# A change to a kernel

A Trainium2 kernel in Tile for eight cores. Each change is traced through the code before it is run; then its result is given, and at the end why.

## The inputs

From the reference program:

~~~python
kernel_name = 'mk_hybrid_d1_jaxref_r8_59172a'
~~~

The reference program's inputs, by name, type and shape, before any split over the cores:

~~~text
L0_attn_a_x: bfloat16 [8, 512, 128]
L0_attn_a_Wq: bfloat16 [128, 128]
L0_attn_a_bq: bfloat16 [128]
L0_attn_a_Wk: bfloat16 [128, 128]
L0_attn_a_bk: bfloat16 [128]
L0_attn_a_Wv: bfloat16 [128, 128]
L0_attn_a_bv: bfloat16 [128]
L0_attn_a_Wo: bfloat16 [128, 128]
L0_attn_a_bo: bfloat16 [128]
L0_attn_a_rel_emb: bfloat16 [32, 16]
L0_attn_b_Wq: bfloat16 [128, 128]
L0_attn_b_bq: bfloat16 [128]
L0_attn_b_Wk: bfloat16 [128, 128]
L0_attn_b_bk: bfloat16 [128]
L0_attn_b_Wv: bfloat16 [128, 128]
L0_attn_b_bv: bfloat16 [128]
L0_attn_b_Wp: bfloat16 [128, 128]
L0_attn_b_bp: bfloat16 [128]
L0_ffn_gate_w: bfloat16 [128, 8]
L0_ffn_gate_b: bfloat16 [8]
L0_ffn_w1: bfloat16 [8, 128, 512]
L0_ffn_b1: bfloat16 [8, 512]
L0_ffn_w2: bfloat16 [8, 512, 128]
L0_ffn_b2: bfloat16 [8, 128]
L0_ffn_ws1: bfloat16 [128, 512]
L0_ffn_bs1: bfloat16 [512]
L0_ffn_ws2: bfloat16 [512, 128]
L0_ffn_bs2: bfloat16 [128]
~~~

## The kernel

This version passes the check below.

~~~python
import math
import ml_dtypes
import numpy as np
from concourse import bass, mybir
AF = mybir.ActivationFunctionType
ALU = mybir.AluOpType
AX = mybir.AxisListType
F32 = mybir.dt.float32
BF16 = mybir.dt.bfloat16
P = 128
NB = 4
H = 16
EPS = 1e-5
MASK = -30000.0
SHIFT = 76.0
SCALE = 8 ** (-0.5)
SUM_MIN = math.exp(-60.0)
BIAS_MAX = 12.0
SUM_MAX = 1e37
def input_shard_spec():
    return {"L0_attn_a_x": (("core_a", "core_b", "hbm"), None, None)}
def _consts():
    bf = ml_dtypes.bfloat16
    ident = np.eye(P, dtype=np.float32)
    e = np.zeros((P, 512), np.float32)
    for g in range(4):
        for j in range(4):
            for dd in range(8):
                e[(4 * g + j) * 8 + dd, g * 128 + j * 32 + 1 + dd] = 1.0
                e[(4 * g + j) * 8 + dd, g * 128 + j * 32 + 9 + dd] = -1.0
    r = np.arange(P)
    maskr = np.where(r[:, None] + r[None, :] >= 127, 0.0, MASK)
    hm = (r[:, None] // 32 == np.arange(4)[None, :]).astype(np.float32)
    rows = np.stack([r % 32 == 17, r % 32 == 0], axis=1).astype(np.float32)
    c1 = np.concatenate([ident, e, ident[:, ::-1]], axis=1).astype(bf)
    c2 = np.concatenate([hm, rows, maskr, -ident, -2 * ident], axis=1).astype(bf)
    n = np.arange(384) - 127
    npos = np.maximum(n, 0)
    large = 16 + (
        np.log(np.maximum(npos, 1).astype(np.float32) / np.float32(16))
        / np.float32(math.log(8.0))
        * np.float32(16)
    ).astype(np.int32)
    large = np.minimum(large, 31)
    bucket = np.where(npos < 16, npos, large)
    oh = np.zeros((33, 384 + 512), np.float32)
    oh[bucket, np.arange(384)] += 1.0
    oh[31, 0:384] -= 1.0
    oh[32, 0:384] = np.where(n >= 0, 0.0, MASK)
    for g in range(4):
        for j in range(4):
            oh[4 * g + j, 384 + g * 128 + 32 * j + 17] = 1.0
    return c1, c2, oh.astype(bf)
def kernel(tc, ins, outs):
    nc = tc.nc
    out = outs[0]
    I = {k.replace("L0_", ""): v for k, v in ins.items()}
    c1_np, c2_np, oh_np = _consts()
    c1_d = nc.inline_tensor(c1_np, name="c1_const")
    c2_d = nc.inline_tensor(c2_np, name="c2_const")
    oh_d = nc.inline_tensor(oh_np, name="oh_const")
    fd = nc.dram_tensor("bias_scratch", [16, 384], BF16)
    fx = nc.dram_tensor("bias_exp_scratch", [16, 384], BF16)
    from contextlib import ExitStack
    with ExitStack() as st:
        cp = st.enter_context(tc.sbuf_pool(name="cpool", bufs=1))
        wk = st.enter_context(tc.sbuf_pool(name="wk", bufs=3))
        xp = st.enter_context(tc.sbuf_pool(name="xp", bufs=5))
        ptp = st.enter_context(tc.sbuf_pool(name="ptp", bufs=2))
        big = st.enter_context(tc.psum_pool(name="big", bufs=2))
        fpool = st.enter_context(tc.psum_pool(name="fpool", bufs=2))
        bpool = st.enter_context(tc.psum_pool(name="bpool", bufs=2))
        def fr():
            return fpool.tile([P, 512], F32, tag="fr", name="fr")
        def bk():
            return bpool.tile([P, 512], F32, tag="bk", name="bk")
        main = ExitStack()
        main.enter_context(tc.block(schedule_with_timeline_sim=True))
        x_sb = cp.tile([P, NB, P], BF16, name="x_sb")
        nc.sync.dma_start(out=x_sb[:], in_=I["attn_a_x"][:, :, :].rearrange("o (b p) d -> p (o b) d", p=P))
        rel = cp.tile([33, 16], BF16, name="rel")
        nc.sync.dma_start(out=rel[0:32, :], in_=I["attn_a_rel_emb"][:, :])
        oh = cp.tile([33, 896], BF16, name="oh")
        nc.sync.dma_start(out=oh[:], in_=oh_d[:, :])
        wa = cp.tile([P, 4, P], BF16, name="wa")
        bqc = cp.tile([P, 2], BF16, name="bqc")
        nc.sync.dma_start(out=wa[:, 1, :], in_=I["attn_a_Wk"][:, :])
        c1 = cp.tile([P, 768], BF16, name="c1")
        nc.sync.dma_start(out=c1[:], in_=c1_d[:, :])
        nc.sync.dma_start(out=wa[:, 0, :], in_=I["attn_a_Wq"][:, :])
        c2 = cp.tile([P, 390], BF16, name="c2")
        nc.sync.dma_start(out=c2[:], in_=c2_d[:, :])
        nc.sync.dma_start(out=bqc[:, 0:1], in_=I["attn_a_bq"][:].unsqueeze(1))
        nc.sync.dma_start(out=wa[:, 2, :], in_=I["attn_a_Wv"][:, :])
        ident = c1[:, 0:P]
        flip = c1[:, 640:768]
        hm = c2[:, 0:4]
        row17 = c2[:, 4:5]
        row0 = c2[:, 5:6]
        maskr = c2[:, 6:134]
        nid1 = c2[:, 134:262]
        nid2 = c2[:, 262:390]
        bvc = cp.tile([P, 2], BF16, name="bvc")
        bo = cp.tile([1, 2, P], BF16, name="bo")
        nhalf = cp.tile([P, 1], F32, name="nhalf")
        nc.gpsimd.memset(nhalf[:], -0.5)
        nc.vector.memset(rel[32:33, :], 0.5 / SCALE)
        ones = cp.tile([1, P], BF16, name="ones")
        nc.vector.memset(ones[:], 1.0)
        onesc = cp.tile([P, 1], BF16, name="onesc")
        nc.vector.memset(onesc[:], 1.0)
        junk = cp.tile([1, 8], F32, name="junk")
        nc.vector.memset(junk[:], 0.0)
        nc.scalar.activation(out=junk[:], in_=junk[:], func=AF.Exp)
        zero = cp.tile([P, 1], BF16, name="zero")
        nc.vector.memset(zero[:], 0.0)
        qbd = [cp.tile([P, 4, 4, P], BF16, name=f"qbd{i}") for i in range(NB)]
        for i in (3,):
            nc.scalar.copy(out=qbd[i][:].rearrange("p g j q -> p (g j q)"), in_=zero[:].to_broadcast([P, 2048]))
        xn0 = [xp.tile([P, P], BF16, tag="xn", name="xn") for b in range(NB)]
        mv4 = cp.tile([P, NB, 2], F32, name="mv4")
        def first_norm():
            for b in range(NB):
                stt = wk.tile([P, 6], F32, tag="stt", name="stt")
                nc.vector.bn_stats(out=stt[:], in_=x_sb[:, b, :])
                nc.vector.bn_aggr(out=mv4[:, b, :], in_=stt[:])
            ve4 = cp.tile([P, NB], F32, name="ve4")
            rs4 = cp.tile([P, NB], F32, name="rs4")
            ve = nc.vector.tensor_scalar(out=ve4[:].unsqueeze(2), in0=mv4[:, :, 1:2], scalar1=EPS, scalar2=None, op0=ALU.add)
            for h in (slice(0, 2), slice(2, 4)):
                pw = nc.gpsimd.tensor_tensor(out=rs4[:, h], in0=ve4[:, h], in1=nhalf[:].to_broadcast([P, 2]), op=ALU.pow)
            for b in range(NB):
                nc.vector.tensor_scalar(
                    out=xn0[b][:], in0=x_sb[:, b, :], scalar1=mv4[:, b, 0:1], scalar2=rs4[:, b : b + 1], op0=ALU.subtract, op1=ALU.mult
                )
            return ve, pw
        nc.gpsimd.memset(qbd[0][:], 0.0)
        ve, pw = first_norm()
        ps = bk()
        nc.tensor.matmul(ps[0:16, 0:384], rel[:], oh[:, 0:384], start=True, stop=True)
        fe = cp.tile([16, 384], BF16, name="fe")
        nc.scalar.mul(fe[:], ps[0:16, 0:384], 2.0 * SCALE)
        nc.sync.dma_start(out=fd[:, :], in_=fe[:])
        fex = cp.tile([16, 384], BF16, name="fex")
        nc.scalar.activation(out=fex[:], in_=ps[0:16, 0:384], func=AF.Exp, scale=SCALE)
        tb = cp.tile([P, H, 2, P], BF16, name="tb")
        base = fd[:, :]
        for hh in range(2):
            src = bass.AP(base.tensor, hh * 8 * 384, [[1, P], [384, 8], [1, 2 * P]])
            nc.sync.dma_start(out=tb[:, 8 * hh : 8 * hh + 8, :, :].rearrange("p h t q -> p h (t q)"), in_=src)
        nc.sync.dma_start(out=fx[:, :], in_=fex[:])
        etb = cp.tile([P, H, P], BF16, name="etb")
        src = bass.AP(fx[:, :].tensor, P, [[1, P], [384, H], [1, P]])
        nc.sync.dma_start(out=etb[:], in_=src)
        nc.sync.dma_start(out=wa[:, 3, :], in_=I["attn_a_Wo"][:, :])
        with tc.issue_after(ve.ins):
            bmx = cp.tile([16, 1], F32, name="bmx")
            nc.vector.reduce_max(out=bmx[:], in_=ps[0:16, 0:384], axis=AX.X)
            cvec = cp.tile([16, 1], BF16, name="cvec")
            nc.vector.tensor_scalar(
                out=cvec[:], in0=bmx[:], scalar1=2.0 * SCALE, scalar2=-2.0 * SHIFT, op0=ALU.mult, op1=ALU.add
            )
            bok = cp.tile([16, 1], F32, name="bok")
            nc.vector.tensor_scalar(out=bok[:], in0=bmx[:], scalar1=BIAS_MAX / SCALE, scalar2=None, op0=ALU.is_le)
        kb_ = cp.tile([P, 2, 4], F32, name="kb_")
        qbias = cp.tile([P, 2, 2, 4], F32, name="qbias")
        ps = bk()
        for g in range(4):
            nc.tensor.matmul(ps[:, g : g + 1], oh[0:16, 384 + g * P : 384 + g * P + P], cvec[:], start=True, stop=True)
        nc.vector.tensor_tensor(out=kb_[:, 0, :], in0=ps[:, 0:4], in1=row0.to_broadcast([P, 4]), op=ALU.add)
        def q_bias(l):
            ps = bk()
            for g in range(4):
                nc.tensor.matmul(ps[:, g : g + 1], c1[:, P + g * P : 2 * P + g * P], bqc[:, l : l + 1], start=True, stop=True)
            nc.vector.tensor_copy(out=qbias[:, l, 1, :], in_=ps[:, 0:4])
            nc.vector.tensor_tensor(out=qbias[:, l, 0, :], in0=ps[:, 0:4], in1=row17.to_broadcast([P, 4]), op=ALU.add)
        wqk = cp.tile([P, 2, 2, 512], BF16, name="wqk")
        wv = cp.tile([P, 2, P], BF16, name="wv")
        wo = cp.tile([P, 2, P], BF16, name="wo")
        def keep_warm(mm, n):
            with tc.issue_after(mm.ins):
                ps = bk()
                for _ in range(n):
                    nc.tensor.matmul(ps[:, 0:P], ident, c1[:, 0:P], start=True, stop=True)
        for i in (1, 0):
            ps = fr()
            mm = nc.tensor.matmul(ps[:], wa[:, i, :], c1[:, P:640], start=True, stop=True)
            nc.scalar.copy(out=wqk[:, 0, i, :], in_=ps[:])
        ps = fr()
        nc.tensor.matmul(ps[:, 0:P], wa[:, 2, :], ident, start=True, stop=True)
        nc.scalar.copy(out=wv[:, 0, :], in_=ps[:, 0:P])
        q_bias(0)
        vaug = []
        for l in range(2):
            row = []
            for b in range(NB):
                v = cp.tile([P, H, 9], BF16, name=f"vaug{l}{b}")
                nc.vector.memset(v[:, :, 8:9], 1.0)
                row.append(v)
            vaug.append(row)
        kbd = []
        for l in range(2):
            t = cp.tile([P, 4, 4, NB], BF16, name=f"kbd{l}")
            nc.vector.memset(t[:], 0.0)
            kbd.append(t)
        bm = []
        for i in range(2):
            t = cp.tile([P, 4, P], BF16, name=f"bm{i}")
            nc.vector.memset(t[:], 0.0)
            bm.append(t)
        nc.vector.memset(qbd[1][:], 0.0)
        with tc.issue_after(pw.ins):
            nc.gpsimd.memset(qbd[2][:], 0.0)
        chk = cp.tile([P, 2, NB, H], F32, name="chk")
        w1 = cp.tile([P, 9, 512], BF16, name="w1")
        w1b = cp.tile([P, 9, 512], BF16, name="w1b")
        gw = cp.tile([P, 2, 8], BF16, name="gw")
        w2 = cp.tile([P, 9, 4, P], BF16, name="w2")
        b2 = cp.tile([P, P], BF16, name="b2")
        wb = cp.tile([P, 4, P], BF16, name="wb")
        w1a = cp.tile([P, 9, 512], BF16, name="w1a")
        gf = cp.tile([P, 8], F32, name="gf")
        gh = cp.tile([P, 8], BF16, name="gh")
        gl = cp.tile([P, 8], BF16, name="gl")
        bvf = cp.tile([P, 2], F32, name="bvf")
        xnm, cpad = [], []
        def later_loads():
            nc.sync.dma_start(out=bvc[:, 0:1], in_=I["attn_a_bv"][:].unsqueeze(1))
            nc.sync.dma_start(out=bo[:, 0, :], in_=I["attn_a_bo"][:].unsqueeze(0))
            nc.sync.dma_start(out=bvc[:, 1:2], in_=I["attn_b_bv"][:].unsqueeze(1))
            nc.sync.dma_start(out=bo[:, 1, :], in_=I["attn_b_bp"][:].unsqueeze(0))
            nc.sync.dma_start(out=bqc[:, 1:2], in_=I["attn_b_bq"][:].unsqueeze(1))
            N = P - 1
            nc.gpsimd.memset(w1b[96:P, :, :], 0.0)
            nc.gpsimd.memset(gw[96:P, 1, :], 0.0)
            nc.sync.dma_start(out=w1[0:N, 8, :], in_=I["ffn_ws1"][0:N, :])
            nc.sync.dma_start(out=w1[N:P, 8, :], in_=I["ffn_bs1"][:].unsqueeze(0))
            nc.sync.dma_start(out=w1b[0:N, 8, :], in_=I["ffn_ws1"][N, :].partition_broadcast(N))
            nc.sync.dma_start(out=w1[0:N, 0:8, :], in_=I["ffn_w1"][:, 0:N, :].rearrange("e d h -> d e h"))
            nc.sync.dma_start(out=w1[N:P, 0:8, :], in_=I["ffn_b1"][:, :].unsqueeze(0))
            nc.sync.dma_start(out=w1b[0:N, 0:8, :], in_=I["ffn_w1"][:, N, :].partition_broadcast(N))
            nc.sync.dma_start(out=gw[0:N, 0, :], in_=I["ffn_gate_w"][0:N, :])
            nc.sync.dma_start(out=gw[N:P, 0, :], in_=I["ffn_gate_b"][:].unsqueeze(0))
            nc.sync.dma_start(out=gw[0:N, 1, :], in_=I["ffn_gate_w"][N, :].partition_broadcast(N))
            nc.sync.dma_start(out=w2[:, 8, :, :], in_=I["ffn_ws2"][:, :].rearrange("(p c) d -> p c d", c=4))
            nc.sync.dma_start(out=w2[:, 0:8, :, :], in_=I["ffn_w2"][:, :, :].rearrange("e (p c) d -> p e c d", c=4))
            nc.gpsimd.memset(b2[:], 0.0)
            nc.sync.dma_start(out=b2[0:8, :], in_=I["ffn_b2"][:, :])
            nc.sync.dma_start(out=b2[8:9, :], in_=I["ffn_bs2"][:].unsqueeze(0))
            for i, w in enumerate(["Wq", "Wk", "Wv", "Wp"]):
                nc.sync.dma_start(out=wb[:, i, :], in_=I["attn_b_" + w][:, :])
            for b in range(NB):
                t = cp.tile([P, P], BF16, name=f"xnm{b}")
                nc.gpsimd.memset(t[:, 127:128], 1.0)
                xnm.append(t)
            for b in range(NB):
                t = cp.tile([P, P], BF16, name=f"cpad{b}")
                nc.gpsimd.memset(t[:], 0.0)
                nc.gpsimd.memset(t[:, 8:9], 1.0)
                cpad.append(t)
        def gate_weights():
            nc.gpsimd.tensor_tensor(out=gf[:], in0=gw[:, 0, :], in1=gw[:, 1, :], op=ALU.subtract)
            nc.gpsimd.tensor_copy(out=gh[:], in_=gf[:])
            nc.gpsimd.tensor_tensor(out=gl[:], in0=gf[:], in1=gh[:], op=ALU.subtract)
        def expert_weights(es):
            for e in es:
                nc.vector.tensor_tensor(out=w1a[:, e, :], in0=w1[:, e, :], in1=w1b[:, e, :], op=ALU.subtract)
        def layer_b_weights():
            nc.gpsimd.memset(wqk[:, 1, :, :], 0.0)
            for i in range(2):
                dst = wqk[:, 1, i, :].rearrange("p (h c) -> p h c", c=32)
                src = wb[:, i, :].rearrange("p (h c) -> p h c", c=8)
                nc.gpsimd.tensor_copy(out=dst[:, :, 1:9], in_=src)
                nc.gpsimd.tensor_scalar(out=dst[:, :, 9:17], in0=src, scalar1=-1.0, scalar2=None, op0=ALU.mult)
            nc.gpsimd.tensor_copy(out=wv[:, 1, :], in_=wb[:, 2, :])
            nc.gpsimd.tensor_copy(out=wo[:, 1, :], in_=wb[:, 3, :])
            q_bias(1)
            nc.vector.tensor_copy(out=kb_[:, 1, :], in_=row0.to_broadcast([P, 4]))
            nc.vector.scalar_tensor_tensor(
                out=kb_[:, 1, :], in0=row17.to_broadcast([P, 4]), scalar=-2.0 * SHIFT, in1=kb_[:, 1, :], op0=ALU.mult, op1=ALU.add
            )
        def layernorm(x_ap, out_ap, width):
            stt = wk.tile([P, 6], F32, tag="stt", name="stt")
            nc.vector.bn_stats(out=stt[:], in_=x_ap)
            mv = wk.tile([P, 2], F32, tag="mv", name="mv")
            nc.vector.bn_aggr(out=mv[:], in_=stt[:])
            ve = wk.tile([P, 1], F32, tag="ve", name="ve")
            nc.vector.tensor_scalar(out=ve[:], in0=mv[:, 1:2], scalar1=EPS, scalar2=None, op0=ALU.add)
            rs = wk.tile([P, 1], F32, tag="rs", name="rs")
            ins = nc.gpsimd.tensor_tensor(out=rs[:], in0=ve[:], in1=nhalf[:], op=ALU.pow)
            nc.vector.tensor_scalar(
                out=out_ap, in0=x_ap[:, 0:width], scalar1=mv[:, 0:1], scalar2=rs[:], op0=ALU.subtract, op1=ALU.mult
            )
            return ins
        def transpose_to(dst, src, pool, tag, perm=None, add=None, act=False):
            pt = pool.tile([P, P], BF16, tag=tag, name="tp")
            nc.tensor.transpose(pt[:], src, ident if perm is None else perm)
            if act:
                nc.scalar.copy(out=dst, in_=pt[:])
            elif add is None:
                nc.vector.tensor_copy(out=dst, in_=pt[:])
            else:
                nc.vector.tensor_scalar(out=dst, in0=pt[:], scalar1=add, scalar2=None, op0=ALU.add)
        class Attention:
            def __init__(self, l, xs, xouts, exact):
                self.l, self.xs, self.xouts, self.exact = l, xs, xouts, exact
                self.xn, self.xnT, self.kT, self.qT, self.qp, self.qd, self.pts = {}, {}, {}, {}, {}, {}, {}
            def is_exact(self, qb):
                return self.exact or (self.l == 0 and qb == 0)
            def ln(self, qb):
                self.xn[qb] = xp.tile([P, P], BF16, tag="xn", name="xn")
                return layernorm(self.xs[qb], self.xn[qb][:], P)
            def kv(self, qb, act=False, pool=None):
                l = self.l
                xnT = self.xnT[qb] = xp.tile([P, P], BF16, tag="xnT", name="xnT")
                pool, tag = (fpool, "fr") if pool is None else pool
                transpose_to(xnT[:], self.xn[qb][:], pool, tag, flip, act=act)
            def kv2(self, qb, act=False, vact=False, ps=None, ps2=None, values=True):
                l, xnT = self.l, self.xnT[qb]
                ps = fr() if ps is None else ps
                for g in range(4):
                    nc.tensor.matmul(ps[:, g * P : (g + 1) * P], wqk[:, l, 1, g * P : (g + 1) * P], xnT[:], start=True, stop=True)
                kT = self.kT[qb] = cp.tile([P, 4, P], BF16, name=f"kT{qb}", tag=f"kT{l}{qb}")
                self.add_rows(kT, ps, kb_[:, l, :], act)
                if values:
                    self.v(qb, vact, ps2)
                if not self.exact:
                    ks = wk.tile([P, 4, 1], BF16, tag="ks", name="ks")
                    nc.vector.reduce_max(out=ks[:], in_=kT[:], axis=AX.X)
                    nc.vector.tensor_tensor(
                        out=kbd[l][:, :, :, qb : qb + 1],
                        in0=ks[:].unsqueeze(2).to_broadcast([P, 4, 4, 1]),
                        in1=hm.unsqueeze(1).unsqueeze(3).to_broadcast([P, 4, 4, 1]),
                        op=ALU.mult,
                    )
            def v(self, qb, act=False, ps=None):
                ps = fr() if ps is None else ps
                nc.tensor.matmul(ps[:, 0:P], self.xnT[qb][:], wv[:, self.l, :], start=True, stop=True)
                (nc.scalar.copy if act else nc.vector.tensor_copy)(
                    out=vaug[self.l][qb][:, :, 0:8], in_=ps[:, 0:P].rearrange("p (h c) -> p h c", c=8)
                )
            def add_rows(self, out, ps, rows, act):
                if act:
                    for g in range(4):
                        nc.scalar.activation(
                            out=out[:, g, :], in_=ps[:, g * P : (g + 1) * P], func=AF.Identity, bias=rows[:, g : g + 1]
                        )
                else:
                    nc.vector.tensor_tensor(
                        out=out[:],
                        in0=ps[:].rearrange("p (g q) -> p g q", g=4),
                        in1=rows.unsqueeze(2).to_broadcast([P, 4, P]),
                        op=ALU.add,
                    )
            def by_head(self, qb, qT, act=False):
                qd = self.qd[qb]
                done = []
                for j in range(4):
                    rows = slice(32 * j, 32 * j + 32)
                    if act and j == 2:
                        nc.scalar.copy(out=qd[rows, :, j, :], in_=qT[rows, :, :])
                        continue
                    eng = nc.vector if j < 2 and (self.l == 0 or qb == 3) else nc.gpsimd
                    done.append(eng.tensor_copy(out=qd[rows, :, j, :], in_=qT[rows, :, :]))
                return done[1], done[-1]
            def q(self, qb, act=False, pq=None):
                l, nk, exact = self.l, qb + 1, self.is_exact(qb)
                xnT = self.xnT[qb]
                pq = fr() if pq is None else pq
                for g in range(4):
                    mm = nc.tensor.matmul(
                        pq[:, g * P : (g + 1) * P], wqk[:, l, 0, g * P : (g + 1) * P], xnT[:, ::-1], start=True, stop=True
                    )
                qT = self.qT[qb] = wk.tile([P, 4, P], BF16, tag="qT", name="qT")
                self.add_rows(qT, pq, qbias[:, l, 1 if exact else 0, :], act)
                if not exact:
                    qp = self.qp[qb] = wk.tile([P, 4, P], BF16, tag="qp", name="qp")
                    nc.vector.tensor_scalar(out=qp[:], in0=qT[:], scalar1=0.0, scalar2=None, op0=ALU.max)
                return mm
            def q2(self, qb):
                l, nk, exact, qT = self.l, qb + 1, self.is_exact(qb), self.qT[qb]
                qd = self.qd[qb] = qbd[qb]
                bmt = bm[qb % 2]
                bmv = bmt[:].rearrange("p g (j c) -> p g j c", c=32)
                if exact:
                    self.by_head(qb, qT)
                    um = wk.tile([P, 4, 4, NB], BF16, tag="um", name="um")
                    for g in range(4):
                        for kb in range(nk):
                            bp = bk()
                            adds = self.band(g, kb, qb, True)
                            if adds is not None:
                                nc.tensor.matmul(bp[:], ident, adds, start=True, stop=False)
                            for j in range(4):
                                nc.tensor.matmul(
                                    bp[:, j * P : (j + 1) * P],
                                    qd[:, g, j, :],
                                    self.kT[kb][:, g, :],
                                    start=adds is None,
                                    stop=adds is None or j == 3,
                                )
                            nc.vector.reduce_max(
                                out=um[:, g, :, kb : kb + 1], in_=bp[:].rearrange("p (j k) -> p j k", j=4), axis=AX.X
                            )
                    nc.vector.reduce_max(out=bmv[:, :, :, 0:1], in_=um[:, :, :, 0:nk], axis=AX.X)
                else:
                    qp = self.qp[qb]
                    pb = fr()
                    pbv = pb[:, 0:64].rearrange("p (g j s) -> p g j s", g=4, j=4)
                    for g in range(4):
                        mm = nc.tensor.matmul(pb[:, g * 16 : g * 16 + 16], qp[:, g, :], kbd[l][:, g, :, :], start=True, stop=True)
                    nc.vector.reduce_max(out=bmv[:, :, :, 0:1], in_=pbv[:, :, :, 0:nk], axis=AX.X)
                    return mm
            def q3(self, qb, act=False):
                exact, qT, bmt = self.is_exact(qb), self.qT[qb], bm[qb % 2]
                pn = fr()
                for g in range(4):
                    nc.tensor.matmul(pn[:, g * P : (g + 1) * P], bmt[:, g, :], nid1 if exact else nid2, start=True, stop=True)
                nc.vector.tensor_tensor(out=qT[:], in0=pn[:].rearrange("p (g q) -> p g q", g=4), in1=qT[:], op=ALU.add)
                return self.by_head(qb, qT, act)
            def fronts(self, *qbs):
                for step in (self.ln, self.kv, self.kv2, self.q, self.q2, self.q3):
                    for qb in qbs:
                        step(qb)
            def pairs(self, qb):
                us = [(g, kb) for g in range(4) for kb in range(qb + 1)]
                if self.l == 0 and qb == 1:
                    us.sort(key=lambda u: u[1])
                return [us[i : i + 2] for i in range(0, len(us), 2)]
            def band(self, g, kb, qb, adds):
                if self.l == 0:
                    return tb[:, 4 * g : 4 * g + 4, qb - kb, :] if kb == qb or (adds and kb == qb - 1) else None
                return maskr.unsqueeze(1).to_broadcast([P, 4, P]) if adds and kb == qb else None
            def score(self, qb):
                l = self.l
                qd = self.qd[qb]
                self.pts[qb] = {}
                for i, units in enumerate(self.pairs(qb)):
                    bp = big.tile([P, 2, 512], F32, tag="big", name="st")
                    for u, (g, kb) in enumerate(units):
                        adds = self.band(g, kb, qb, self.exact)
                        if adds is not None:
                            nc.tensor.matmul(bp[:, u, :], ident, adds, start=True, stop=False)
                        nc.tensor.matmul(bp[:, u, :], self.kT[kb][:, g, :], qd[:, g, :, :], start=adds is None, stop=True)
                    pt = ptp.tile([P, 2, 4, P], BF16, tag=f"pt{i}", name=f"pt{i}")
                    nc.scalar.activation(
                        out=pt[:].rearrange("p u j q -> p u (j q)"), in_=bp[:], func=AF.Exp, scale=0.5 if l == 0 else 0.5 * SCALE
                    )
                    for u, (g, kb) in enumerate(units):
                        self.pts[qb][(g, kb)] = pt[:, u, :, :]
                        if l == 0 and not self.exact and kb == qb - 1:
                            nc.gpsimd.tensor_tensor(
                                out=pt[:, u, :, :], in0=pt[:, u, :, :], in1=etb[:, 4 * g : 4 * g + 4, :], op=ALU.mult
                            )
                        if l == 1 and not self.exact and kb == qb:
                            nc.gpsimd.affine_select(
                                out=pt[:, u, :, :],
                                in_=pt[:, u, :, :],
                                pattern=[[0, 4], [1, P]],
                                compare_op=ALU.is_ge,
                                fill=0.0,
                                base=-127,
                                channel_multiplier=1,
                            )
            def back(self, qb):
                l, nk = self.l, qb + 1
                po = bk()
                for g in range(4):
                    for j in range(4):
                        h = 4 * g + j
                        for kb in range(nk):
                            nc.tensor.matmul(
                                po[:, h * 9 : h * 9 + 9],
                                self.pts[qb][(g, kb)][:, j, :],
                                vaug[l][kb][:, h, :],
                                start=kb == 0,
                                stop=kb == qb,
                            )
                pov = po[:, 0:144].rearrange("p (h c) -> p h c", c=9)
                sums = chk[:, l, qb, :].unsqueeze(2)
                nc.vector.tensor_scalar(out=sums, in0=pov[:, :, 8:9], scalar1=1e-30, scalar2=None, op0=ALU.max)
                rc = wk.tile([P, H, 1], F32, tag="rc", name="rc")
                nc.vector.reciprocal(out=rc[:], in_=sums)
                ao = wk.tile([P, P], BF16, tag="ao", name="ao")
                nc.vector.tensor_tensor(
                    out=ao[:].rearrange("p (h c) -> p h c", c=8), in0=pov[:, :, 0:8], in1=rc[:].to_broadcast([P, H, 8]), op=ALU.mult
                )
                aoT = wk.tile([P, P], BF16, tag="aoT", name="aoT")
                transpose_to(aoT[:], ao[:], bpool, "bk", add=bvf[:, l : l + 1])
                py = bk()
                nc.tensor.matmul(py[:, 0:P], ones, bo[:, l, :], start=True, stop=False)
                nc.tensor.matmul(py[:, 0:P], aoT[:], wo[:, l, :], start=False, stop=True)
                nc.vector.tensor_tensor(out=self.xouts[qb], in0=py[:, 0:P], in1=self.xs[qb], op=ALU.add)
        class Moe:
            PAIRS = [(0, 1), (2, 3), (4, 5), (6, 7), (8,)]
            def __init__(self, b, xs, xouts):
                self.b, self.x, self.xout = b, xs[b], xouts[b]
            def front(self):
                b = self.b
                self.xnT = xnT = wk.tile([P, P], BF16, tag="xnTm", name="xnTm")
                layernorm(self.x, xnm[b][:, 0:127], 127)
                transpose_to(xnT[:], xnm[b][:], fpool, "fr")
                pl = fr()
                nc.tensor.matmul(pl[:, 0:8], xnT[:], gh[:], start=True, stop=False)
                nc.tensor.matmul(pl[:, 0:8], xnT[:], gl[:], start=False, stop=True)
                lg = wk.tile([P, 8], F32, tag="lg", name="lg")
                nc.vector.tensor_copy(out=lg[:], in_=pl[:, 0:8])
                mx = wk.tile([P, 8], F32, tag="mx", name="mx")
                nc.vector.max(out=mx[:], in_=lg[:])
                d = wk.tile([P, 1], F32, tag="d", name="d")
                nc.vector.tensor_tensor(out=d[:], in0=mx[:, 0:1], in1=mx[:, 1:2], op=ALU.subtract)
                v = wk.tile([P, 8], F32, tag="v", name="v")
                nc.vector.tensor_scalar(out=v[:], in0=lg[:], scalar1=mx[:, 1:2], scalar2=0.5, op0=ALU.is_ge, op1=ALU.mult)
                u = wk.tile([P, 8], F32, tag="u", name="u")
                nc.vector.scalar_tensor_tensor(
                    out=u[:], in0=lg[:], scalar=mx[:, 0:1], in1=v[:], op0=ALU.is_ge, op1=ALU.subtract
                )
                self.route = u, v, d
                self.acc = self.x
                self.todo = []
            def gates(self):
                b = self.b
                u, v, d = self.route
                th = wk.tile([P, 1], F32, tag="th", name="th")
                nc.scalar.activation(out=th[:], in_=d[:], func=AF.Tanh, scale=0.5)
                c = self.c = wk.tile([P, 8], F32, tag="c", name="c")
                nc.vector.scalar_tensor_tensor(out=c[:], in0=u[:], scalar=th[:], in1=v[:], op0=ALU.mult, op1=ALU.add)
            def bias(self):
                b = self.b
                nc.vector.tensor_copy(out=cpad[b][:, 0:8], in_=self.c[:])
                cT = self.cT = wk.tile([P, P], BF16, tag="cT", name="cT")
                transpose_to(cT[:], cpad[b][:], fpool, "fr")
            def experts(self, i):
                es = self.PAIRS[i]
                n = len(es)
                hp = big.tile([P, 2, 4, P], F32, tag="big", name="hp")
                for k, e in enumerate(es):
                    for ch in range(4):
                        nc.tensor.matmul(hp[:, k, ch, :], w1a[:, e, ch::4], self.xnT[:], start=True, stop=True)
                hs = wk.tile([P, 2, 4, P], BF16, tag="hs", name="hs")
                nc.scalar.activation(out=hs[:, 0:n, :, :], in_=hp[:, 0:n, :, :], func=AF.Gelu)
                if i == 0:
                    self.gates()
                if i == 2:
                    self.bias()
                self.todo.append((es, hs))
                if i > 0:
                    self.second()
                if i == 4:
                    self.second()
            def second(self):
                es, hs = self.todo.pop(0)
                py = bk()
                for k, e in enumerate(es):
                    o = py[:, k * P : (k + 1) * P]
                    for ch in range(4):
                        nc.tensor.matmul(o, hs[:, k, ch, :], w2[:, e, ch, :], start=ch == 0, stop=(ch == 3 and e != 8))
                    if e == 8:
                        nc.tensor.matmul(o, self.cT[:], b2[:], start=False, stop=True)
                for k, e in enumerate(es):
                    o = py[:, k * P : (k + 1) * P]
                    if e == 8:
                        nc.vector.tensor_tensor(out=self.xout, in0=o, in1=self.acc, op=ALU.add)
                    else:
                        acc = wk.tile([P, P], F32, tag="acc", name="acc")
                        nc.vector.scalar_tensor_tensor(
                            out=acc[:], in0=o, scalar=self.c[:, e : e + 1], in1=self.acc, op0=ALU.mult, op1=ALU.add
                        )
                        self.acc = acc[:]
        xs0 = [x_sb[:, b, :] for b in range(NB)]
        def blocks(name):
            ts = [cp.tile([P, P], F32, name=f"{name}{b}") for b in range(NB)]
            return [t[:] for t in ts]
        x1, x2, x3 = blocks("x1_"), blocks("x2_"), blocks("x3_")
        PIECES = [(0, 1), (2,), (3,)]
        mine = [cp.tile([P, len(bs) * P + (2 if i == 0 else 0)], BF16, name=f"mine{i}") for i, bs in enumerate(PIECES)]
        every = [cp.tile([P, 8, len(bs) * P + (2 if i == 0 else 0)], BF16, name=f"every{i}") for i, bs in enumerate(PIECES)]
        xo = [mine[i][:, k * P : (k + 1) * P] for i, bs in enumerate(PIECES) for k in range(len(bs))]
        flag = cp.tile([1, 1], mybir.dt.int32, name="flag")
        def check():
            flat = chk[:].rearrange("p l b h -> p (l b h)")
            lo = wk.tile([P, 1], F32, tag="lo", name="lo")
            hi = wk.tile([P, 1], F32, tag="hi", name="hi")
            nc.vector.tensor_reduce(out=lo[:], in_=flat, axis=AX.X, op=ALU.min)
            nc.vector.tensor_reduce(out=hi[:], in_=flat, axis=AX.X, op=ALU.max)
            nc.vector.tensor_scalar(out=hi[:], in0=hi[:], scalar1=SUM_MAX, scalar2=None, op0=ALU.is_le)
            nc.vector.scalar_tensor_tensor(out=lo[:], in0=lo[:], scalar=SUM_MIN, in1=hi[:], op0=ALU.is_ge, op1=ALU.mult)
            nc.vector.tensor_tensor(out=lo[0:16, :], in0=lo[0:16, :], in1=bok[:], op=ALU.mult)
            nc.vector.tensor_scalar(
                out=mine[0][:, 2 * P : 2 * P + 2], in0=lo[:].to_broadcast([P, 2]), scalar1=1.0, scalar2=None, op0=ALU.is_lt
            )
        def read_flag():
            bad = wk.tile([P, 1], F32, tag="bad", name="bad")
            nc.vector.reduce_max(out=bad[:], in_=every[0][:, :, 2 * P : 2 * P + 1], axis=AX.XY)
            badb = wk.tile([P, 1], BF16, tag="badb", name="badb")
            nc.vector.tensor_copy(out=badb[:], in_=bad[:])
            ps = bk()
            nc.tensor.matmul(ps[0:1, 0:1], badb[:], onesc[:], start=True, stop=True)
            nc.vector.tensor_copy(out=flag[:], in_=ps[0:1, 0:1])
        def gather(i):
            with tc.collective(replica_groups=[list(range(8))], shared_outs=[every[i][:]], sems=1) as cc:
                (recv,) = cc.sems
                inc = cc.remote_dma_broadcast_einops(every[i][:], mine[i][:], remote_sem=recv, repeat="R p f -> S p R f")
                cc.wait_inc(recv, inc, acquire=[every[i][:]])
            for k, b in enumerate(PIECES[i]):
                nc.sync.dma_start(
                    out=out[:, b * P : (b + 1) * P, :].rearrange("r p d -> p r d"), in_=every[i][:, :, k * P : (k + 1) * P]
                )
        def body(exact, first):
            A = Attention(0, xs0, x1, exact)
            M = [Moe(b, x1, x2) for b in range(NB)]
            B = Attention(1, x2, x3, exact)
            N = [Moe(b, x3, xo) for b in range(NB)]
            if first:
                A.xn = dict(enumerate(xn0))
                with tc.issue_after(pw.ins):
                    later_loads()
            else:
                for qb in range(NB):
                    A.ln(qb)
            A.kv(0, True)
            A.kv(1, True)
            t0 = big.tile([P, 2, 512], F32, tag="big", name="t0")
            t1 = big.tile([P, 2, 512], F32, tag="big", name="t1")
            A.kv2(0, False, True, t0[:, 0, :], fr())
            A.kv2(1, True, True, t1[:, 0, :], fr())
            mm = A.q(1, True, bk())
            A.kv(2, False, (bpool, "bk"))
            A.kv2(2, False, False, t0[:, 1, :], values=False)
            mm = A.q(2, True, t1[:, 1, :])
            if first:
                keep_warm(mm, 24)
            mm = A.q2(1)
            dv, pl = A.q3(1, act=True)
            if first:
                with tc.issue_after(dv.ins):
                    nc.vector.tensor_copy(out=bvf[:], in_=bvc[:])
                    ps = bk()
                    nc.tensor.matmul(ps[:, 0:P], wa[:, 3, :], ident, start=True, stop=True)
                    nc.vector.tensor_copy(out=wo[:, 0, :], in_=ps[:, 0:P])
            A.q2(2)
            A.score(1)
            A.q3(2)
            A.v(2)
            A.score(2)
            A.kv(3)
            A.kv2(3)
            A.q(3)
            A.q2(3)
            A.q3(3)
            A.back(1)
            A.q(0)
            A.score(3)
            A.q2(0)
            dv, pl = A.q3(0)
            A.back(2)
            A.score(0)
            if first:
                with tc.issue_after(dv.ins), tc.issue_after(pl.ins):
                    gate_weights()
                    expert_weights([0, 1, 2, 3])
                    layer_b_weights()
            M[1].front()
            A.back(3)
            A.back(0)
            M[1].experts(0)
            M[0].front()
            for i in range(1, 5):
                if first and 0 < i < 4:
                    with tc.issue_after(dv.ins):
                        expert_weights(Moe.PAIRS[i + 1])
                M[1].experts(i)
            M[0].experts(0)
            B.ln(1)
            M[0].experts(1)
            B.kv(1)
            B.kv2(1)
            M[2].front()
            M[0].experts(2)
            B.q(1)
            M[0].experts(3)
            M[0].experts(4)
            M[2].experts(0)
            B.ln(0)
            M[2].experts(1)
            B.kv(0)
            B.kv2(0)
            M[3].front()
            M[2].experts(2)
            B.q(0)
            M[2].experts(3)
            B.q2(0)
            B.q2(1)
            M[2].experts(4)
            B.q3(0)
            B.q3(1)
            M[3].experts(0)
            B.ln(2)
            M[3].experts(1)
            B.kv(2)
            B.kv2(2)
            M[3].experts(2)
            B.q(2)
            M[3].experts(3)
            B.q2(2)
            M[3].experts(4)
            B.q3(2)
            B.fronts(3)
            B.score(0)
            B.score(1)
            B.back(0)
            B.score(2)
            B.back(1)
            N[0].front()
            B.score(3)
            B.back(2)
            N[0].experts(0)
            B.back(3)
            if not exact:
                check()
            N[1].front()
            for b in range(NB):
                for i in range(0 if b else 1, 5):
                    N[b].experts(i)
                    if i == 1 and b + 2 < NB:
                        N[b + 2].front()
                if b:
                    gather(b - 1)
                if b == 1 and not exact:
                    read_flag()
        engines = {mybir.EngineType.Activation, mybir.EngineType.SP}
        with tc.manual_schedule(engines=engines):
            body(False, True)
        main.close()
        redo = nc.values_load(flag[0:1, 0:1], min_val=0, max_val=P)
        with tc.If(redo > 0):
            with tc.manual_schedule(engines=engines):
                body(True, False)
~~~

## The check

Each version is built for the chip and then run in the instruction-level simulator with its race detector on. The run must end, and the outputs must be finite and agree with the reference within bounds. A version can fail by a data race, a semaphore race, a deadlock, NaN or inf, wrong values, a read of memory that it has not written, or a refusal by the build. The simulator fills memory that was never written with NaN and refuses most reads of bytes that still belong to an earlier tile. Tile gives a tile its slot at its first write; tiles of one tag take their slots in the order in which the code first writes them, while other ready work may be reordered; a deadlock over slots is found when the kernel is built.

## Change 1, to the kernel above

~~~diff
--- before.py
+++ after.py
@@ -279,7 +279,7 @@
             nc.vector.scalar_tensor_tensor(
                 out=kb_[:, 1, :], in0=row17.to_broadcast([P, 4]), scalar=-2.0 * SHIFT, in1=kb_[:, 1, :], op0=ALU.mult, op1=ALU.add
             )
-        def layernorm(x_ap, out_ap, width):
+        def layernorm(x_ap, out_ap, width, eng=None):
             stt = wk.tile([P, 6], F32, tag="stt", name="stt")
             nc.vector.bn_stats(out=stt[:], in_=x_ap)
             mv = wk.tile([P, 2], F32, tag="mv", name="mv")
@@ -288,7 +288,7 @@
             nc.vector.tensor_scalar(out=ve[:], in0=mv[:, 1:2], scalar1=EPS, scalar2=None, op0=ALU.add)
             rs = wk.tile([P, 1], F32, tag="rs", name="rs")
             ins = nc.gpsimd.tensor_tensor(out=rs[:], in0=ve[:], in1=nhalf[:], op=ALU.pow)
-            nc.vector.tensor_scalar(
+            (eng or nc.vector).tensor_scalar(
                 out=out_ap, in0=x_ap[:, 0:width], scalar1=mv[:, 0:1], scalar2=rs[:], op0=ALU.subtract, op1=ALU.mult
             )
             return ins
@@ -309,7 +309,9 @@
                 return self.exact or (self.l == 0 and qb == 0)
             def ln(self, qb):
                 self.xn[qb] = xp.tile([P, P], BF16, tag="xn", name="xn")
-                return layernorm(self.xs[qb], self.xn[qb][:], P)
+                return layernorm(self.xs[qb], self.xn[qb][:], P, nc.gpsimd if self.spare(qb) else None)
+            def spare(self, qb):
+                return self.l == 1 and qb < 2
             def kv(self, qb, act=False, pool=None):
                 l = self.l
                 xnT = self.xnT[qb] = xp.tile([P, P], BF16, tag="xnT", name="xnT")
@@ -360,9 +362,10 @@
                     if act and j == 2:
                         nc.scalar.copy(out=qd[rows, :, j, :], in_=qT[rows, :, :])
                         continue
-                    eng = nc.vector if j < 2 and (self.l == 0 or qb == 3) else nc.gpsimd
+                    dve = (4, 2, 2, 2)[qb] if self.l == 0 else (0, 0, 4, 2)[qb]
+                    eng = nc.vector if j < dve else nc.gpsimd
                     done.append(eng.tensor_copy(out=qd[rows, :, j, :], in_=qT[rows, :, :]))
-                return done[1], done[-1]
+                return done[0], done[-1]
             def q(self, qb, act=False, pq=None):
                 l, nk, exact = self.l, qb + 1, self.is_exact(qb)
                 xnT = self.xnT[qb]
@@ -449,7 +452,7 @@
                     for u, (g, kb) in enumerate(units):
                         self.pts[qb][(g, kb)] = pt[:, u, :, :]
                         if l == 0 and not self.exact and kb == qb - 1:
-                            nc.gpsimd.tensor_tensor(
+                            (nc.vector if g % 2 else nc.gpsimd).tensor_tensor(
                                 out=pt[:, u, :, :], in0=pt[:, u, :, :], in1=etb[:, 4 * g : 4 * g + 4, :], op=ALU.mult
                             )
                         if l == 1 and not self.exact and kb == qb:
@@ -530,7 +533,7 @@
                 nc.vector.tensor_copy(out=cpad[b][:, 0:8], in_=self.c[:])
                 cT = self.cT = wk.tile([P, P], BF16, tag="cT", name="cT")
                 transpose_to(cT[:], cpad[b][:], fpool, "fr")
-            def experts(self, i):
+            def experts(self, i, ps=None):
                 es = self.PAIRS[i]
                 n = len(es)
                 hp = big.tile([P, 2, 4, P], F32, tag="big", name="hp")
@@ -545,12 +548,12 @@
                     self.bias()
                 self.todo.append((es, hs))
                 if i > 0:
-                    self.second()
+                    self.second(ps)
                 if i == 4:
-                    self.second()
-            def second(self):
+                    self.second(ps)
+            def second(self, ps=None):
                 es, hs = self.todo.pop(0)
-                py = bk()
+                py = (ps or bk)()
                 for k, e in enumerate(es):
                     o = py[:, k * P : (k + 1) * P]
                     for ch in range(4):
@@ -652,40 +655,40 @@
             A.q(0)
             A.score(3)
             A.q2(0)
+            A.back(2)
             dv, pl = A.q3(0)
-            A.back(2)
+            M[1].front()
             A.score(0)
+            A.back(3)
             if first:
                 with tc.issue_after(dv.ins), tc.issue_after(pl.ins):
                     gate_weights()
                     expert_weights([0, 1, 2, 3])
+            A.back(0)
+            if first:
+                with tc.issue_after(dv.ins), tc.issue_after(pl.ins):
+                    expert_weights([4, 5, 6, 7, 8])
                     layer_b_weights()
-            M[1].front()
-            A.back(3)
-            A.back(0)
-            M[1].experts(0)
+            M[1].experts(0, fr)
             M[0].front()
+            M[2].front()
             for i in range(1, 5):
-                if first and 0 < i < 4:
-                    with tc.issue_after(dv.ins):
-                        expert_weights(Moe.PAIRS[i + 1])
-                M[1].experts(i)
+                M[1].experts(i, fr)
             M[0].experts(0)
             B.ln(1)
             M[0].experts(1)
             B.kv(1)
             B.kv2(1)
-            M[2].front()
             M[0].experts(2)
             B.q(1)
             M[0].experts(3)
             M[0].experts(4)
             M[2].experts(0)
             B.ln(0)
+            M[3].front()
             M[2].experts(1)
             B.kv(0)
             B.kv2(0)
-            M[3].front()
             M[2].experts(2)
             B.q(0)
             M[2].experts(3)
@@ -693,9 +696,9 @@
             B.q2(1)
             M[2].experts(4)
             B.q3(0)
-            B.q3(1)
             M[3].experts(0)
             B.ln(2)
+            B.q3(1)
             M[3].experts(1)
             B.kv(2)
             B.kv2(2)
~~~

### Trace

1. The hunks, in the diff's order.
 - `layernorm` gains `eng`, and its last `tensor_scalar` may run on GpSimd (tiles `xn`, `mv`, `rs`).
 - `ln` passes `nc.gpsimd` where `spare(qb)` holds, that is layer 1 with qb 0 or 1.
 - `by_head` chooses the engine with a table `dve`, and returns `done[0]` in place of `done[1]`.
 - In `score`, the `etb` multiply alternates VectorE and GpSimd by `g % 2` (tags `pt{i}`).
 - `experts` and `second` take `ps`, so `py` may come from `fr` (fpool, 2 banks) instead of `bk`.
 - `body`: `A.back(2)` moves before `A.q3(0)`. `M[1].front()` moves to just after `A.q3(0)`. `A.back(3)` moves before the weight block, which is split in two. The late `expert_weights` calls are folded in, and `M[2].front()` and `M[3].front()` move earlier. `B.q3(1)` moves after `B.ln(2)`.

2. Layernorm on GpSimd: are the operands legal? `x_ap` is `x2[qb]`, an SBUF F32 tile. `mv[:, 0:1]` and `rs[:]` are [128,1] F32 tiles in SBUF, and `out_ap` is an SBUF bf16 tile. The Trainium skill's PSUM page bars GpSimd from PSUM, and none of these is in PSUM. `rs` is written on GpSimd by `pow` and read on GpSimd with the same partitions, so each core reads its own 16. Tile orders this pair and the rest. This closes.

3. `by_head` for each case.
 - Layer 0, qb 1, `act=True`: j=0 and j=1 go to VectorE, j=2 goes to ScalarE with `continue`, j=3 goes to GpSimd. `done` has three entries; `done[0]` is VectorE and `done[-1]` is GpSimd.
 - Layer 0, qb 0: `dve` is 4, so all four go to VectorE. `dv` is j=0 and `pl` is j=3, both on VectorE.
 - Layer 1, qb 0: `dve` is 0, so all go to GpSimd.
 
 Sources and targets are `qT` and `qbd`, both SBUF, and each copy stays on rows 32j to 32j+31. With `pl` on VectorE, `issue_after(pl.ins)` restrains only VectorE instructions, so the GpSimd part of `gate_weights` and `layer_b_weights` has no such edge. Those edges only order a queue, and data order comes from tile accesses, so nothing is lost in correctness here.

4. `score`: `pt` is SBUF bf16 and `etb` is SBUF bf16, legal on VectorE. For qb=1, the kb=0 units are g=0..3, so g=1 and g=3 go to VectorE. Two engines may then write one `pt` tile, but in separate halves `u`, after the same `exp`. `back` reads `pts` afterwards. Closed.

5. `second(ps)`: `fr()` gives [128,512] F32, one 2 KiB bank, the same shape as `bk()`. For a pair, columns 0:128 and 128:256 are written. Each group starts and ends before the next group begins in that bank. In `M[1].experts(2)`, `bias()` takes an `fr` slot for the transpose before `second` takes another. Could two `fr` slots lock? The transpose is evacuated by `transpose_to` immediately and its tile has no later reader, so its slot frees. Closed.

6. The `ptp` slots after the reordering: each `pt{i}` has 2. Layer 0 scores run 1, 2, 3, 0. `score(3)` reuses the slots of qb 1, freed by `A.back(1)`, which precedes it. `score(0)` uses i=0 and i=1 and needs qb 2's slots, freed by `A.back(2)`, which now precedes it by even more. `A.back(3)` follows `score(3)`, and `A.back(0)` follows `score(0)`. No cycle.

7. `M[1].front()` at its new place: who writes what it reads? It follows `A.q3(0)`.
 - `self.x` is `x1[1]`, written by `A.back(1)`, which stands before `A.q(0)`. Present.
 - `xnm[1]`: column 127 comes from `later_loads`, and columns 0:127 from `layernorm(self.x, xnm[b][:, 0:127], 127)`. Present.
 - `xnT` comes from `transpose_to`. Present.
 - `gh` and `gl` are read by `nc.tensor.matmul(pl[:, 0:8], xnT[:], gh[:], start=True, stop=False)` and the `gl` matmul after it.

8. Who writes `gh` and `gl`? The printed writers are `nc.gpsimd.tensor_copy(out=gh[:], in_=gf[:])` and `nc.gpsimd.tensor_tensor(out=gl[:], ...)`, both only in `gate_weights()`. That function is called once, in `body`, under `if first:`. Before the change the order was `gate_weights()` and then `M[1].front()`. After it, the order is:
 `dv, pl = A.q3(0)` / `M[1].front()` / `A.score(0)` / `A.back(3)` / `if first: ... gate_weights()`.
 So on the first body the matmul on `gh` stands in the program ahead of the only write of `gh`.

9. Could an earlier write save it? `later_loads` loads `gw` and clears `gw[96:P, 1, :]`, but touches neither `gh` nor `gl`; those are only declared, `gh = cp.tile([P, 8], BF16, name="gh")`. A search of the preamble for a memset of either finds none. Could Tile order the read after the later write? Dependencies follow the traced order: a read followed by a write is a write-after-read, so the write would wait for the read, never the reverse. `issue_after` adds edges to `dv` and `pl` only, and delays `gate_weights` rather than bringing it forward. Moreover the tile takes its slot at its first write, and at this read it has had none.

10. What this leads to: on every schedule the gate matmul for block 1 uses 128×8 bytes of `gh`, and then of `gl`, that no instruction has written. The simulator fills such bytes with NaN, so the logits would be NaN if it ran on. The read itself is the first event, whether it is caught at build or in the run. `body(True, False)` would come later and find them written, but the first body precedes it.

11. Remaining moves, briefly. `w1a` is read by `M[1].experts(0, fr)`, after `expert_weights([0, 1, 2, 3])` and `expert_weights([4, 5, 6, 7, 8])`: in order. `layer_b_weights` precedes `B.kv2(1)`. `M[2].front()` reads `x1[2]` from `A.back(2)` and stands after `gate_weights`. Tag `xnTm` has 3 slots for M1, M0 and M2; `M[3].front()` comes after `M[1].experts(4)`, so M1's slot is free. The route tiles `u`, `v`, `d` of M1, M0 and M2 also fit 3 slots, and M1's are consumed by `gates` in `experts(0)`. `B.q3(1)` needs `bm[1]`, next written at `B.fronts(3)`, which is later. `qT` has 3 slots: B's qb 1, 0 and 2 fit.

12. Weighing: races, slot cycles and illegal operands all closed. One certain fault remains, the read of `gh` and `gl` ahead of their only writer. It depends on no timing. The forecast is a failure by a read of memory never written; NaN in the logits would only be its consequence, and a refusal at build would be the same read caught earlier.

Verdict before the run: it reads memory that it has not written, or goes out of bounds (chance of passing: 3 in 100).

### Result

The version read memory that it had not written, or went out of bounds.

~~~text
concourse.bass_interp.WorkerFailure: Worker process crashed during simulation: 1 (exit code 1), 2 (exit code 1), 3 (exit code 1), 4 (exit code 1), 5 (exit code 1), 6 (exit code 1), 7 (exit code 1), 8 (exit code 1)
Worker 1 raised RuntimeError: Attempt to read data for sbuf tensor gh_260 (id: 68) accessed memory that's uninitialized
(The other workers' errors are in this exception's `raised`, and on stderr.)
~~~

## Trying a fix

Step 8 already found this fault. The message's `gh_260` (id: 68) is its tile `gh`, read uninitialized in `M[1].front()` on all eight workers. `gl` has the same slip. Calling `gate_weights()` ahead of that front supplies both tiles and keeps the front early.

~~~diff
--- before.py
+++ after.py
@@ -658,4 +658,7 @@
             A.back(2)
             dv, pl = A.q3(0)
+            if first:
+                with tc.issue_after(dv.ins), tc.issue_after(pl.ins):
+                    gate_weights()
             M[1].front()
             A.score(0)
@@ -663,5 +666,4 @@
             if first:
                 with tc.issue_after(dv.ins), tc.issue_after(pl.ins):
-                    gate_weights()
                     expert_weights([0, 1, 2, 3])
             A.back(0)
~~~

`gate_weights()` is traced before every gate matmul, so `gh` and `gl` are written first; its own source `gw` comes from `later_loads()`. The move adds no tile, bank or cycle: its three GpSimd instructions wait only for loads. `w1a` and the layer 1 weights still precede their readers. The remaining risk is a second fault in the reordered fronts, or in slots of three-slot tags, that the early stop hid. Chance of passing: 88 in 100.

The patched version passed the check.

The patched version passes, so gate weights written ahead of the moved front suffice in the simulator; it was not run on a chip. The patch cures the fault and gives up only `gate_weights()` standing after `A.back(3)`; any place after `later_loads()` and before `M[1].front()` would give the front its weights. "on all eight workers": the read is printed for worker 1 alone. "wait only for loads": they also wait for the memset of `gw[96:P, 1, :]` and for one another.

## Why change 1 failed

Tile takes dependencies from traced order, so a write traced after a read is a write after that read and cannot be moved ahead of it. The message shows the unwritten read of `gh`; that its only write is traced later is read from the code. Before the change, `gate_weights()` stood ahead of every `front()` in the first body. A chip would be harmed too (not run): block 1's gate matmuls would multiply by whatever bytes lay in those tiles, so its routing would be arbitrary.

The trace in hindsight. The forecast was right; steps 7 to 9 decided it. Step 10 says "128×8 bytes of `gh`"; the tile is `[P, 8]` BF16, so 128×8 elements, 2048 bytes. Step 9 says that `issue_after` on `dv` and `pl` "delays `gate_weights`"; as step 3 found, both are on VectorE after the change, and `gate_weights()` is all GpSimd, so it gets no edge and no delay from them. The conclusion of step 9 does not need that remark. The result settles that the build accepted the program and that the simulator stopped at the read itself, before any NaN in the logits could be reported. That the races and slot cycles of steps 4 to 6 close is borne out in the build and the simulator by the patched version, which keeps those lines.

To carry over. When a block that reads weights is moved earlier in a Tile kernel, find the traced position of each operand's only writer, helper calls under `if first:` included, because a write traced after the read cannot be scheduled ahead of it.
